# A change to a kernel

A Trainium2 kernel in Tile. Each change is traced through the code before it is run; then its result is given, and at the end why.

## The kernel

This version passes the check below. Parts that the changes do not touch are left out, as marked.

~~~python
from contextlib import ExitStack
import ml_dtypes
import numpy as np
import concourse.bacc as bacc
import concourse.bass as bass
import concourse.tile as tile
from concourse import mybir
from concourse._compat import with_exitstack
from concourse.bass_utils import run_bass_kernel_spmd
F32 = mybir.dt.float32
BF16 = mybir.dt.bfloat16
AF = mybir.ActivationFunctionType
ALU = mybir.AluOpType
AX = mybir.AxisListType
PSUM = bass.MemoryType.PSUM
P = 128
B, L = 32, 256
NT = B * L
CH = 512
NCH = NT // CH
DI, DS, DTR, DCONV = 256, 16, 8, 4
E = 8
H, HD = 16, 8
LH, NLAT = 4, 64
FF = 512
NEG = -1.0e30
SCALE = float(1.0 / np.sqrt(HD))
# ... lines 28 to 49 left out
def spaced(w, x):
    w = np.asarray(w)
    out = np.zeros((w.shape[0], 8, 16), np.float32)
    out[:, :, :HD] = w.reshape(w.shape[0], 2, 8, HD)[:, x]
    return out.reshape(w.shape[0], P)
def pack_inputs(i):
    mam, com, att, row, taps = (Packed() for _ in range(5))
# ... lines 57 to 99 left out
    att.add("wv", i[p + "qkv_w"][:, 2 * P :])
    row.add("bv", i[p + "qkv_b"][2 * P :].reshape(1, -1))
    att.add("rq", i[p + "rq_w"])
# ... lines 103 to 132 left out
def shape_constants():
    c = Packed()
    c.add("ident", np.eye(P, dtype=np.float32))
    c.add("center", np.eye(P, dtype=np.float32) - np.float32(1.0 / P))
    c.add("mean", np.full((P, 1), 1.0 / P, np.float32))
    c.add("mhalf", np.full((P, 4), -0.5, np.float32))
# ... lines 139 to 141 left out
    par = (feat[:, None] // 16) % 2 == np.arange(2)[None]
    c1.add("par", par.astype(np.float32))
    c1.add("ninth", (feat[:, None] % 16 == HD).astype(np.float32))
# ... lines 145 to 151 left out
    c1.add("lheads", (np.arange(32)[:, None] // HD == np.arange(LH)[None]).astype(np.float32))
    rv = np.zeros((P, 2, 32), np.float32)
    for pr in range(2):
        for j in range(2):
            h = 2 * pr + j
            rv[j * NLAT : (j + 1) * NLAT, pr, h * HD : (h + 1) * HD] = 1.0
    c1.add("rvmask", rv)
    half = HD // 2
    inv = np.float32(10000.0) ** (-np.arange(half, dtype=np.float32) * np.float32(2.0) / np.float32(HD))
    ang = (np.arange(L, dtype=np.float32)[:, None] * inv[None]).astype(np.float32)
# ... lines 162 to 165 left out
    c1.add("cosq", cos * SCALE)
    c1.add("sinq", sin * SCALE)
# ... lines 168 to 170 left out
    k = np.arange(L)[None]
    def add_mask(allowed, reps):
        return np.tile(np.where(allowed, 0.0, NEG), (1, reps))
    q1 = q + P
    first = (k < q)[:, :P]
    window = (k < q1) & (k >= q1 - P) & (k >= 1)
    lat = np.arange(NLAT)[None]
    kk, qq = np.arange(P)[:, None], np.arange(L)[None]
    before = np.where(qq < P, kk < qq, (kk >= qq - P) & (kk >= 1))
    masks = np.concatenate(
        [
            np.eye(P),
            add_mask(first, 4),
            add_mask(window, 2),
            add_mask(before, 2),
            add_mask((kk < qq)[:, :P], 4),
            add_mask((k <= q)[:, :P], 4),
            add_mask((kk <= qq)[:, :P], 4),
            add_mask(lat < q // 4, LH),
            add_mask(lat < q1 // 4, LH),
# ... lines 191 to 193 left out
    return c, c1, masks
@with_exitstack
def hybrid_kernel(ctx: ExitStack, tc, x_d, out_d, d, packs):
    nc = tc.nc
    mam, com, att, row, tap, cst, cst1 = (packs[k] for k in ("mam", "com", "att", "row", "tap", "cst", "cst1"))
    keep = ctx.enter_context(tc.tile_pool(name="keep", bufs=1))
    xs = [keep.tile([P, CH], F32, name=f"x{c}") for c in range(NCH)]
# ... lines 201 to 204 left out
    for c in range(NCH):
        nc.sync.dma_start(xs[c], x_d[:, c * CH : (c + 1) * CH])
    nc.scalar.dma_start(row_t, d["row"].partition_broadcast(P))
    late_t = {}
    def K(name):
        return cst.view(cst_t, name) if name in cst.at else cst1.view(late_t["cst1"], name)
    def W(name):
        return com.view(com_t, name) if name in com.at else att.view(late_t["att"], name)
    def R(name):
        s, _, w = row.at[name]
        return row_t[:, s : s + w]
    ident = K("ident")
    def two(ap):
        return ap.rearrange("p (b t) -> p b t", b=2)
    def spread_rstd(pool, ps, sq, eps):
        vps = ps.tile([P, CH], F32, tag="m", name="vps")
        for t in range(4):
            nc.tensor.matmul(vps[:, t : t + 1], sq[:, t * P : (t + 1) * P], K("mean"), start=True, stop=True)
        var = pool.tile([P, 4], F32, tag="ln_var", name="var")
        nc.vector.tensor_scalar_add(var, vps[:, 0:4], eps)
        rstd = pool.tile([P, 4], F32, tag="ln_rstd", name="rstd")
        nc.gpsimd.tensor_tensor(rstd, var, K("mhalf"), ALU.pow)
        rb = ps.tile([P, CH], F32, tag="m", name="rb")
        for t in range(4):
            nc.tensor.matmul(
                rb[:, t * P : (t + 1) * P], rstd[:, t : t + 1].to_broadcast([P, P]), ident, start=True, stop=True
            )
        return rb
    def norm(pool, ps, src):
        cps = ps.tile([P, CH], F32, tag="m", name="cps")
        nc.tensor.matmul(cps, K("center"), src, start=True, stop=True)
        sq = pool.tile([P, CH], F32, tag="ln_sq", name="sq")
        nc.scalar.activation(sq, cps, AF.Square)
# ... lines 238 to 243 stand in the diff
    with ExitStack() as ph:
        wp = ph.enter_context(tc.tile_pool(name="mw", bufs=1))
        p1 = ph.enter_context(tc.tile_pool(name="m1", bufs=1))
        ps = ph.enter_context(tc.tile_pool(name="mps", bufs=2, space=PSUM))
        mam_t = wp.tile([P, mam.n], F32, name="mam_t")
        nc.scalar.dma_start(mam_t, d["mam"])
        tap_t = p1.tile([P, tap.n], F32, name="tap_t")
        nc.scalar.dma_start(tap_t, d["tap"].partition_broadcast(P))
        nc.gpsimd.dma_start(com_t, d["com"])
        def M(name):
            return mam.view(mam_t, name)
        wconv, A = {}, {}
        for s in "fb":
            wconv[s] = wp.tile([P, DCONV, DI], F32, name="wconv" + s)
            at, _, w = tap.at[s]
# ... lines 259 to 262 left out
            nc.scalar.activation(ea.rearrange("p h n -> p (h n)"), M("A_log" + s), AF.Exp)
# ... lines 264 to 266 left out
        xnp = p1.tile([P, B, L + 2 * PAD], F32, name="xnp")
        nc.gpsimd.memset(xnp[:, :, 0:PAD], 0.0)
        nc.gpsimd.memset(xnp[:, :, L + PAD : L + 2 * PAD], 0.0)
        with tc.tile_pool(name="mln", bufs=3) as lp:
            for c in range(NCH):
                xin = lp.tile([P, CH], F32, tag="xin", name="xin")
                layernorm(lp, ps, xs[c], xin)
                nc.gpsimd.tensor_add(xs[c], xs[c], xin)
                xc, rb = norm(lp, ps, xin)
                t = lp.tile([P, CH], F32, tag="ln_t", name="t")
                nc.vector.scalar_tensor_tensor(t, xc, M("g"), rb, ALU.mult, ALU.mult)
                nc.vector.tensor_scalar_add(xnp[:, 2 * c : 2 * c + 2, PAD : PAD + L], two(t), M("b"))
        p2 = ph.enter_context(tc.tile_pool(name="m2", bufs=2))
        p3 = ph.enter_context(tc.tile_pool(name="m3", bufs=3))
        for c in range(NCH):
            bb = slice(2 * c, 2 * c + 2)
            act, gate = {}, {}
            for s in "fb":
                act[s] = p2.tile([P, 2, CH], F32, tag="act" + s, name="act" + s)
                gate[s] = p2.tile([P, 2, CH], F32, tag="gate" + s, name="gate" + s, bufs=1)
                for h in range(2):
                    ips = ps.tile([P, CH], F32, tag="m", name="ips")
                    for j in range(DCONV):
                        at = j if s == "f" else 2 * PAD - j
                        nc.tensor.matmul(
                            ips,
                            wconv[s][:, j, h * P : (h + 1) * P],
                            xnp[:, bb, at : at + L],
# ... lines 295 to 297 left out
                    nc.scalar.activation(act[s][:, h, :], ips, AF.Silu, bias=M("conv_b" + s)[:, h : h + 1])
                    zps = ps.tile([P, CH], F32, tag="m", name="zps")
                    nc.tensor.matmul(
                        zps,
                        M("in_w" + s)[:, DI + h * P : DI + (h + 1) * P],
                        xnp[:, bb, PAD : PAD + L],
# ... lines 304 to 308 left out
            for s in "fb":
# ... lines 310 to 315 left out
                nc.scalar.copy(xdbl, dps[0:NX, :])
                delta = p2.tile([P, 2, CH], F32, tag="delta", name="delta")
                du = p2.tile([P, 2, CH], F32, tag="du", name="du")
                for h in range(2):
                    tps = ps.tile([P, CH], F32, tag="m", name="tps")
                    nc.tensor.matmul(
                        tps, M("dtp" + s)[:, h * P : (h + 1) * P], xdbl[0:DTR, :], start=True, stop=True
                    )
                    bias = M("dtp_b" + s)[:, h : h + 1]
                    pos = p2.tile([P, CH], F32, tag="sp_pos", name="pos", bufs=1)
                    nc.scalar.activation(pos, tps, AF.Relu, bias=bias)
                    u = p2.tile([P, CH], F32, tag="sp_u", name="u", bufs=1)
                    nc.scalar.activation(u, tps, AF.Abs, bias=bias)
                    nc.scalar.activation(u, u, AF.Exp, scale=-1.0)
# ... lines 330 to 339 left out
                for n in range(DS):
                    bps = ps.tile([P, CH], F32, tag="bc", name="bps")
                    nc.tensor.matmul(
                        bps, ident[0:NX, DTR + n : DTR + n + 1].to_broadcast([NX, P]), xdbl, start=True, stop=True
                    )
                    bsb = p3.tile([P, CH], F32, tag="bsb", name="bsb")
                    nc.scalar.copy(bsb, bps)
                    cps = ps.tile([P, CH], F32, tag="cc", name="cps")
                    nc.tensor.matmul(
                        cps,
                        ident[0:NX, DTR + DS + n : DTR + DS + n + 1].to_broadcast([NX, P]),
# ... lines 351 to 354 left out
                    for h in range(2):
                        dA = p3.tile([P, CH], F32, tag="dA", name="dA")
                        nc.scalar.activation(dA, delta[:, h, :], AF.Exp, scale=A[s][:, h, n : n + 1])
                        dBu = p3.tile([P, CH], F32, tag="dBu", name="dBu")
                        nc.gpsimd.tensor_mul(dBu, du[:, h, :], bsb)
                        hs = p3.tile([P, CH], F32, tag="hs", name="hs")
                        for b in range(2):
                            cut = slice(b * L, (b + 1) * L)
                            views = [t[:, cut] if s == "f" else t[:, cut][:, ::-1] for t in (hs, dA, dBu)]
                            nc.vector.tensor_tensor_scan(*views, 0.0, ALU.mult, ALU.add)
                        nc.vector.tensor_mul(hs, hs, cps)
                        nc.tensor.matmul(yps[h], ident, hs, start=(n == 0), stop=(n == DS - 1))
                y = p2.tile([P, 2, CH], F32, tag="y", name="y", bufs=1)
                for h in range(2):
                    nc.vector.scalar_tensor_tensor(
                        y[:, h, :], act[s][:, h, :], M("D" + s)[:, h : h + 1], yps[h], ALU.mult, ALU.add
# ... lines 371 to 377 left out
                nc.scalar.copy(ydir[s], ops)
            pw = M("proj").rearrange("p (h o) -> p h o", h=2)
            pps = ps.tile([P, CH], F32, tag="m", name="pps")
            for h, s in enumerate("fb"):
                nc.tensor.matmul(pps, pw[:, h, :], ydir[s], start=(h == 0), stop=(h == 1))
            nc.vector.scalar_tensor_tensor(xs[c], pps, M("proj_b"), xs[c], ALU.add, ALU.add)
    late = ctx.enter_context(tc.tile_pool(name="late", bufs=1))
    late_t["cst1"] = late.tile([P, cst1.n], F32, name="cst1_t")
    late_t["att"] = late.tile([P, att.n], F32, name="att_t")
    mask_t = late.tile([P, d["masks"].shape[1]], BF16, name="mask_t")
    nc.sync.dma_start(late_t["cst1"], d["cst1"])
    nc.sync.dma_start(late_t["att"], d["att"])
    nc.sync.dma_start(mask_t, d["masks"])
    identb = mask_t[:, 0:P]
    pwf = late.tile([P, 3, P], F32, name="pwf")
    pwb = late.tile([P, 1], F32, name="pwb")
    rqbs = late.tile([32, 1], F32, name="rqbs")
    with tc.tile_pool(name="prep", bufs=1, space=PSUM) as pp:
# ... lines 396 to 400 left out
    nc.vector.tensor_scalar_mul(rqbs, W("rq_b"), SCALE)
    def route(pool, ps, src, weight, bias):
        lps = ps.tile([P, CH], F32, tag="m", name="lps")
        for t in range(4):
            nc.tensor.matmul(
                lps[:, t * E : (t + 1) * E], src[:, t * P : (t + 1) * P], weight, start=True, stop=True
            )
        def new(tag, shape=(P, 4, E)):
            return pool.tile(list(shape), F32, tag="rt_" + tag, name="rt_" + tag)
        def wide(ap):
            return ap.unsqueeze(2).to_broadcast([P, 4, E])
        rev = K("rev").rearrange("p (t e) -> p t e", t=4)
        l3 = lps[:, 0 : 4 * E].rearrange("p (t e) -> p t e", t=4)
        lg = new("lg")
        if bias is None:
            nc.vector.tensor_copy(lg, l3)
        else:
            nc.vector.tensor_add(lg, l3, bias.unsqueeze(1).to_broadcast([P, 4, E]))
        def best(v, tag):
            top = new("top" + tag, (P, 4))
            nc.vector.tensor_reduce(top, v, AX.X, ALU.max)
# ... lines 422 to 425 left out
            nc.vector.tensor_reduce(first, eq, AX.X, ALU.max)
# ... lines 427 to 431 left out
        nc.vector.scalar_tensor_tensor(rest, one1, -3.0e38, lg, ALU.mult, ALU.add)
# ... lines 433 to 436 left out
        nc.scalar.activation(th, gap, AF.Tanh, scale=0.5)
        w1, w2 = new("w1", (P, 4)), new("w2", (P, 4))
        nc.vector.tensor_scalar(w1, th, -0.5, 0.5, ALU.mult, ALU.add)
        nc.vector.tensor_scalar(w2, th, 0.5, 0.5, ALU.mult, ALU.add)
# ... lines 441 to 445 left out
    def spread_weight(ps, rw, e, bufs):
        wps = ps.tile([P, CH], F32, tag="w", name="wps", bufs=bufs)
        for t in range(4):
            nc.tensor.matmul(
                wps[:, t * P : (t + 1) * P], rw[:, t, e : e + 1].to_broadcast([P, P]), ident, start=True, stop=True
            )
        return wps
    def l0_ffn():
        with ExitStack() as ph:
            p2 = ph.enter_context(tc.tile_pool(name="f0", bufs=2))
            p3 = ph.enter_context(tc.tile_pool(name="f0b", bufs=3))
            ps = ph.enter_context(tc.tile_pool(name="f0ps", bufs=2, space=PSUM))
            exp_w = W("exp_w").rearrange("p (e o) -> p e o", e=E)
            for c in range(NCH):
                x = xs[c]
                xp = p2.tile([P, 2, L + 2], F32, tag="xp", name="xp")
                nc.gpsimd.memset(xp[:, :, 0:2], 0.0)
                xin = xp[:, :, 2 : L + 2]
                xc, rb = norm(p2, ps, x)
                nc.vector.tensor_mul(xin, two(xc), two(rb))
                cps = ps.tile([P, CH], F32, tag="e", name="cps")
                for j in range(3):
                    nc.tensor.matmul(cps, pwf[:, j, :], xp[:, :, j : j + L], start=(j == 0), stop=(j == 2))
                x1 = p2.tile([P, CH], F32, tag="x1", name="x1")
                nc.scalar.activation(x1, cps, AF.Silu, bias=pwb)
                nc.gpsimd.tensor_add(two(x1), two(x1), xin)
                rw = route(p2, ps, x1, W("rt0"), R("rt0_b"))
                comb = p2.tile([P, CH], F32, tag="comb", name="comb")
                for e in range(E):
                    eps = ps.tile([P, CH], F32, tag="e", name="eps")
                    nc.tensor.matmul(eps, exp_w[:, e, :], x1, start=True, stop=True)
                    ye = p3.tile([P, CH], F32, tag="ye", name="ye")
                    nc.scalar.activation(ye, eps, AF.Silu, bias=W("exp_b")[:, e : e + 1])
# ... lines 479 to 488 left out
                sq = p2.tile([P, CH], F32, tag="ln_sq", name="sq")
                nc.scalar.activation(sq, t, AF.Square)
                rr = spread_rstd(p2, ps, sq, 1e-6)
                hh = p2.tile([P, CH], F32, tag="hh", name="hh")
                nc.vector.scalar_tensor_tensor(hh, t, W("norm_w"), rr, ALU.mult, ALU.mult)
# ... lines 494 to 496 left out
                nc.scalar.activation(gl, dps[0:32, :], AF.Gelu, bias=W("ffd_b"))
# ... lines 498 to 501 left out
    def rnn():
        with ExitStack() as ph:
            p1 = ph.enter_context(tc.tile_pool(name="r1", bufs=1))
            p2 = ph.enter_context(tc.tile_pool(name="r2", bufs=2))
            ps = ph.enter_context(tc.tile_pool(name="rps", bufs=2, space=PSUM))
            xin = p1.tile([P, B, L], F32, name="xin")
            hs = p1.tile([P, L, B], F32, name="hs")
            for c in range(NCH):
                xc, rb = norm(p2, ps, xs[c])
                nc.vector.tensor_mul(xin[:, 2 * c : 2 * c + 2, :], two(xc), two(rb))
            G = CH // B
            for g in range(L // G):
                hps = ps.tile([P, G, B], F32, tag="h", name="hps")
                nc.tensor.matmul(
                    hps,
                    W("rnnB"),
                    xin[:, :, g * G : (g + 1) * G].rearrange("p b t -> p t b"),
                    start=True,
                    stop=False,
                    skip_group_check=True,
                )
                for j in range(G):
                    t = g * G + j
                    if t:
                        nc.tensor.matmul(
                            hps[:, j, :], W("rnnA"), hs[:, t - 1, :], start=False, stop=True, skip_group_check=True
                        )
                    nc.scalar.activation(hs[:, t, :], hps[:, j, :], AF.Tanh)
            for c in range(NCH):
                bb = slice(2 * c, 2 * c + 2)
                yps = ps.tile([P, CH], F32, tag="y", name="yps")
                nc.tensor.matmul(yps, W("rnnC"), hs[:, :, bb].rearrange("p t b -> p b t"), start=True, stop=True)
                o = p2.tile([P, CH], F32, tag="o", name="o")
                nc.vector.tensor_add(two(o), two(yps), xin[:, bb, :])
                xc, rb = norm(p2, ps, o)
# ... lines 537 to 599 stand in the diff
            for b in range(2):
# ... lines 601 to 682 stand in the diff
            v = pool.tile([P, H, 32], F32, name=f"vb{n}")
            nc.gpsimd.memset(v, 0.0)
            pair = v.rearrange("p (g i) f -> p g (i f)", i=2)
            for at in (HD, 32 + 16 + HD):
                nc.gpsimd.memset(pair[:, :, at : at + 1], 1.0)
            vbs.append(v)
        for n in range(4):
            m = pool.tile([P, 2 * P], F32, name=f"nm{n}")
            nc.gpsimd.memset(m, 0.0)
            nms.append(m)
        def of(c):
            k = 4 * (c % 2)
            return [vbs[k : k + 2], vbs[k + 2 : k + 4]], [nms[0:2], nms[2:4]]
        return of
    def project_values(ps, src, weight, bias, vb):
        for j in range(2):
            vps = ps.tile([P, CH], F32, tag="m", name="vps")
            nc.tensor.matmul(vps[:, 0:P], src[:, j * P : (j + 1) * P], weight, start=True, stop=True)
            flat = vb[j].rearrange("p h f -> p (h f)")
            diag = bass.AP(flat.tensor, flat.offset, [list(flat.ap[0]), [64, 8], [48, 2], [1, HD]])
            v3 = vps[:, 0:P].rearrange("p (g i f) -> p g i f", g=8, i=2)
            if bias is None:
                nc.vector.tensor_copy(diag, v3)
            else:
                nc.vector.tensor_add(diag, v3, bias.rearrange("p (g i f) -> p g i f", g=8, i=2))
    mo = P
    m_first, m_window, m_before, m_firstT, m_causal, m_causalT, m_lat = (
        mask_t[:, mo + n * 512 : mo + (n + 1) * 512] for n in range(7)
    )
    masks_a = (m_first, m_window, m_before, m_firstT)
    masks_b = (m_causal, m_causal[:, 0:L], m_causalT[:, 0:L], m_causalT)
    def l1_attn_a():
        with ExitStack() as ph:
            p1 = ph.enter_context(tc.tile_pool(name="a1", bufs=1))
            p2 = ph.enter_context(tc.tile_pool(name="a2", bufs=2))
# ... lines 718 to 780 stand in the diff
                        pool8[:, b, :, :].rearrange("p j l -> p (j l)"),
                        W("rkv")[:, 32:64],
                        start=True,
                        stop=True,
                    )
                    rv = p2.tile([P, 32], F32, tag="rv", name="rv")
                    nc.vector.scalar_tensor_tensor(rv, vps[:, 0:32], 0.25, R("rv_b"), ALU.mult, ALU.add)
                    rvb = p2.tile([P, 2, 32], F32, tag="rvb", name="rvb")
                    nc.gpsimd.tensor_mul(
                        rvb,
# ... lines 791 to 852 stand in the diff
            p2 = ph.enter_context(tc.tile_pool(name="c2", bufs=2))
# ... lines 854 to 868 stand in the diff
                            nc.vector.tensor_mul(two(dst), two(rps), K(tab).unsqueeze(1).to_broadcast([P, 2, L]))
                        if n == "q":
# ... lines 871 to 896 stand in the diff
            p3 = ph.enter_context(tc.tile_pool(name="g3", bufs=3))
            ps = ph.enter_context(tc.tile_pool(name="gps", bufs=2, space=PSUM))
            wp = ph.enter_context(tc.tile_pool(name="gw", bufs=1))
            gu, dn = [], []
            for e in range(E):
                gu.append(wp.tile([P, 2 * FF], F32, name=f"gu{e}"))
                dn.append(wp.tile([P, FF // P, P], F32, name=f"dn{e}"))
                nc.sync.dma_start(gu[e], d["gu"][:, e, :])
                nc.sync.dma_start(dn[e], d["dn"][:, e, :, :])
            for c in range(NCH):
                x = xs[c]
                xin = p2.tile([P, CH], F32, tag="xin", name="xin")
                layernorm(p2, ps, x, xin)
                xc, rb = norm(p2, ps, xin)
                xn = p2.tile([P, CH], F32, tag="xn", name="xn")
                nc.vector.scalar_tensor_tensor(xn, xc, W("f1_g"), rb, ALU.mult, ALU.mult)
# ... lines 913 to 915 left out
                def block(wg, wu, wd, xu, start, stop):
# ... lines 917 to 920 left out
                    s = p3.tile([P, CH], F32, tag="s", name="s")
                    nc.vector.tensor_scalar(s, g_ps, -10.0, 10.0, ALU.max, ALU.min)
                    nc.scalar.activation(s, s, AF.Silu)
                    hh = p3.tile([P, CH], F32, tag="hh", name="hh")
# ... lines 925 to 950 left out
def kernel(**inputs):
    i = {k: np.asarray(v) for k, v in inputs.items()}
    mam, com, att, row, tap, gu, dn = pack_inputs(i)
    cst, cst1, masks = shape_constants()
    arrays = {
# ... lines 956 to 965 left out
        "masks": np.ascontiguousarray(masks),
    }
    nc = bacc.Bacc("TRN2", target_bir_lowering=False, num_devices=1)
    d = {
        n: nc.dram_tensor(f"in_{n}", a.shape, BF16 if n == "masks" else F32, kind="ExternalInput").ap()
# ... lines 971 to 978 left out
    return np.ascontiguousarray(y.T).reshape(B, L, P)
~~~

## The check

Each version is built for the chip and then run in the instruction-level simulator with its race detector on. The run must end, and the outputs must be finite and agree with the reference within bounds. A version can fail by a data race, a semaphore race, a deadlock, NaN or inf, wrong values, a read of memory that it has not written, or a refusal by the build. The simulator fills memory that was never written with NaN and refuses most reads of bytes that still belong to an earlier tile. Tile gives a tile its slot at its first write; tiles of one tag take their slots in the order in which the code first writes them, while other ready work may be reordered; a deadlock over slots is found when the kernel is built. The race detector takes semaphore waits and drains, with what follows from them, as order. Queue order serves between TensorE's matmuls and transposes, except in the row-tile case below; on another engine it does not order a compute instruction's write after an earlier compute instruction's read, whatever the distance. It also counts as data races, when nothing orders them, two engines on one PSUM bank and 32-partition quadrant, reads included; two matmuls from different row tiles of one tiling mode into one bank and quadrant; and two Pool instructions in which different Q7 cores both read or both write the same 16 partitions, the cores being counted from each operand's start partition. A wait on an engine's compute instruction covers its earlier compute instructions. Most reads of SBUF or PSUM bytes last written under another tensor's name are refused, padding included.

## Change 1, to the kernel above

~~~diff
--- before.py
+++ after.py
@@ -238,6 +238,29 @@
         xc = pool.tile([P, CH], F32, tag="ln_xc", name="xc")
         nc.scalar.copy(xc, cps)
         return xc, spread_rstd(pool, ps, sq, 1e-5)
+    def layernorm_steps(pool, ps, src, out):
+        cps = ps.tile([P, CH], F32, tag="m", name="cps")
+        nc.tensor.matmul(cps, K("center"), src, start=True, stop=True)
+        sq = pool.tile([P, CH], F32, tag="ln_sq", name="sq", bufs=1)
+        nc.scalar.activation(sq, cps, AF.Square)
+        xc = pool.tile([P, CH], F32, tag="ln_xc", name="xc", bufs=1)
+        nc.scalar.copy(xc, cps)
+        yield
+        vps = ps.tile([P, CH], F32, tag="m", name="vps")
+        for t in range(4):
+            nc.tensor.matmul(vps[:, t : t + 1], sq[:, t * P : (t + 1) * P], K("mean"), start=True, stop=True)
+        var = pool.tile([P, 4], F32, tag="ln_var", name="var")
+        nc.vector.tensor_scalar_add(var, vps[:, 0:4], 1e-5)
+        rstd = pool.tile([P, 4], F32, tag="ln_rstd", name="rstd")
+        nc.gpsimd.tensor_tensor(rstd, var, K("mhalf"), ALU.pow)
+        yield
+        rb = ps.tile([P, CH], F32, tag="m", name="rb")
+        for t in range(4):
+            nc.tensor.matmul(
+                rb[:, t * P : (t + 1) * P], rstd[:, t : t + 1].to_broadcast([P, P]), ident, start=True, stop=True
+            )
+        nc.vector.tensor_mul(out, xc, rb)
+        yield
     def layernorm(pool, ps, src, out):
         xc, rb = norm(pool, ps, src)
         nc.vector.tensor_mul(out, xc, rb)
@@ -537,63 +560,83 @@
                 y = p2.tile([P, CH], F32, tag="yo", name="y")
                 nc.vector.scalar_tensor_tensor(y, xc, W("rnn_g"), rb, ALU.mult, ALU.mult)
                 nc.vector.scalar_tensor_tensor(xs[c], y, W("rnn_b"), xs[c], ALU.add, ALU.add)
-    def attend(pools, c, qT, kT, kb, qm, vbs, nms, masks, out):
+    def pipeline(make, every):
+        active, c, n = [], 0, 0
+        while c < NCH or active:
+            if c < NCH and n % every == 0:
+                active.append(make(c))
+                c += 1
+            n += 1
+            for g in list(active):
+                if next(g, "end") == "end":
+                    active.remove(g)
+    T = 4
+    def rows(r):
+        return slice(32 * r, 32 * r + 32)
+    def add_mask(o, m, start=False):
+        nc.tensor.matmul(o, identb, m, start=start, stop=not start, skip_group_check=True)
+    def halfmask(o, m, low):
+        o3 = o.rearrange("p (j k) -> p j k", j=2)
+        if m.shape[1] == CH:
+            add_mask(o, m)
+        else:
+            add_mask(o3[:, :, 0:P] if low else o3[:, :, P:L], m.rearrange("p (j k) -> p j k", j=2))
+    def by_parity(pool, src, tag):
+        t = pool.tile([P, 2, CH], F32, tag=tag, name=tag)
+        for j in range(2):
+            nc.vector.tensor_scalar_mul(t[:, j, :], src, K("par")[:, j : j + 1])
+        return t
+    def attend(pools, qT, kT, kb, values, nms, masks, out):
         p2, p3, ps = pools
         m_q0, m_q1, m_k0, m_k1 = masks
-        T = 4
-        def rows(r):
-            return slice(32 * r, 32 * r + 32)
-        def add_mask(o, m, start=False):
-            nc.tensor.matmul(o, identb, m, start=start, stop=not start, skip_group_check=True)
-        def halfmask(o, m, low):
-            o3 = o.rearrange("p (j k) -> p j k", j=2)
-            if m.shape[1] == CH:
-                add_mask(o, m)
-            else:
-                add_mask(o3[:, :, 0:P] if low else o3[:, :, P:L], m.rearrange("p (j k) -> p j k", j=2))
-        def bank(name):
-            return ps.tile([P, CH], F32, tag="s", name=name, bufs=4)
+        def bank(tag):
+            return ps.tile([P, CH], F32, tag=tag, name=tag, bufs=3 if tag == "s" else 2)
         for b in range(2):
             q0, q1 = slice(b * L, b * L + P), slice(b * L + P, (b + 1) * L)
             cut = slice(b * L, (b + 1) * L)
             n0, n1 = (t.rearrange("p (x h f) -> p x h f", x=2, h=8)[:, :, :, HD] for t in nms[b])
-            s0 = [bank("s0") for _ in range(T)]
-            for r in range(T):
-                add_mask(s0[r], m_q0, start=True)
-            for x in range(2):
-                for r in range(T):
-                    nc.tensor.matmul(
-                        s0[r][:, x * L : (x + 1) * L],
-                        qT[x][rows(r), q0],
-                        kb[x][rows(r), :, q0],
-                        start=False,
-                        stop=True,
-                        skip_group_check=True,
-                    )
-            for r in range(T):
-                nc.vector.tensor_reduce(
-                    n0[:, :, 2 * r : 2 * r + 2],
-                    s0[r].rearrange("p (x j k) -> p x j k", x=2, j=2),
-                    AX.X,
-                    ALU.max,
-                    negate=True,
-                )
-            for x in range(2):
-                s1 = [bank("s1") for _ in range(T)]
-                for r in range(T):
-                    nc.tensor.matmul(
-                        s1[r], qT[x][rows(r), q1], kb[x][rows(r), :, cut], start=True, stop=False, skip_group_check=True
-                    )
-                for r in range(T):
-                    halfmask(s1[r], m_q1, False)
-                for r in range(T):
+            for half in range(2):
+                for r in (2 * half, 2 * half + 1):
+                    s0 = bank("s")
+                    add_mask(s0, m_q0, start=True)
+                    for x in range(2):
+                        nc.tensor.matmul(
+                            s0[:, x * L : (x + 1) * L],
+                            qT[x][rows(r), q0],
+                            kb[x][rows(r), :, q0],
+                            start=False,
+                            stop=True,
+                            skip_group_check=True,
+                        )
                     nc.vector.tensor_reduce(
-                        n1[:, x, 2 * r : 2 * r + 2],
-                        s1[r].rearrange("p (j k) -> p j k", j=2),
+                        n0[:, :, 2 * r : 2 * r + 2],
+                        s0.rearrange("p (x j k) -> p x j k", x=2, j=2),
                         AX.X,
                         ALU.max,
                         negate=True,
                     )
+                yield
+            for x in range(2):
+                for half in range(2):
+                    for r in (2 * half, 2 * half + 1):
+                        s1 = bank("s")
+                        nc.tensor.matmul(
+                            s1,
+                            qT[x][rows(r), q1],
+                            kb[x][rows(r), :, cut],
+                            start=True,
+                            stop=False,
+                            skip_group_check=True,
+                        )
+                        halfmask(s1, m_q1, False)
+                        nc.vector.tensor_reduce(
+                            n1[:, x, 2 * r : 2 * r + 2],
+                            s1.rearrange("p (j k) -> p j k", j=2),
+                            AX.X,
+                            ALU.max,
+                            negate=True,
+                        )
+                    yield
         qb = []
         for x in range(2):
             nt = ps.tile([P, CH], F32, tag="m", name="nt")
@@ -601,82 +644,78 @@
                 for j in range(2):
                     at = b * L + j * P
                     nc.tensor.transpose(nt[:, at : at + P], nms[b][j][:, x * P : (x + 1) * P], ident)
-            t = p2.tile([P, 2, CH], F32, tag=f"qb{x}", name=f"qb{x}")
-            for j in range(2):
-                nc.vector.scalar_tensor_tensor(
-                    t[:, j, :], nt, K("par")[:, j : j + 1], qm[x][:, j, :], ALU.mult, ALU.add
-                )
-            qb.append(t)
-        av = [ps.tile([P, CH], F32, tag=f"av{x}", name=f"av{x}", bufs=1) for x in range(2)]
+            qn = p2.tile([P, CH], F32, tag="qn", name="qn", bufs=1)
+            nc.vector.tensor_add(qn, nt, qT[x])
+            qb.append(by_parity(p2, qn, f"qb{x}"))
+            yield
+        vbs = []
         for b in range(2):
-            k0, k1 = slice(b * L, b * L + P), slice(b * L + P, (b + 1) * L)
-            cut = slice(b * L, (b + 1) * L)
-            e0 = []
-            for x in range(2):
-                t0 = [bank("t0") for _ in range(T)]
-                for r in range(T):
-                    nc.tensor.matmul(
-                        t0[r], kT[x][rows(r), k0], qb[x][rows(r), :, cut], start=True, stop=False, skip_group_check=True
-                    )
-                for r in range(T):
-                    halfmask(t0[r], m_k0, True)
-                e = p3.tile([P, T, 2, L], F32, tag="e", name=f"e0{x}", bufs=4)
-                for r in range(T):
-                    nc.scalar.activation(e[:, r], t0[r].rearrange("p (j k) -> p j k", j=2), AF.Exp)
-                e0.append(e)
-            t1 = [bank("t1") for _ in range(T)]
-            for r in range(T):
-                add_mask(t1[r], m_k1, start=True)
-            for x in range(2):
-                for r in range(T):
-                    nc.tensor.matmul(
-                        t1[r][:, x * L : (x + 1) * L],
-                        kT[x][rows(r), k1],
-                        qb[x][rows(r), :, k1],
-                        start=False,
-                        stop=True,
-                        skip_group_check=True,
-                    )
-            e1 = p3.tile([P, T, 2, 2, P], F32, tag="e", name="e1", bufs=4)
-            for r in range(T):
-                nc.scalar.activation(e1[:, r], t1[r].rearrange("p (x j k) -> p x j k", x=2, j=2), AF.Exp)
-            for x in range(2):
-                for i in range(2):
-                    for r in range(T):
+            vbs.append(values(b))
+            yield
+        avs = []
+        for x in range(2):
+            av = ps.tile([P, CH], F32, tag="av", name="av", bufs=1)
+            e1 = p3.tile([P, T, 2, 2, P], F32, tag="e", name="e1", bufs=3)
+            for half in range(2):
+                for r in (2 * half, 2 * half + 1):
+                    t1 = bank("t")
+                    add_mask(t1, m_k1, start=True)
+                    for b in range(2):
+                        k1 = slice(b * L + P, (b + 1) * L)
                         nc.tensor.matmul(
-                            av[x][rows(r), cut],
-                            vbs[b][0][:, 8 * x + 2 * r + i, :],
-                            e0[x][:, r, i, :],
-                            start=(i == 0),
+                            t1[:, b * L : (b + 1) * L],
+                            kT[x][rows(r), k1],
+                            qb[x][rows(r), :, k1],
+                            start=False,
+                            stop=True,
+                            skip_group_check=True,
+                        )
+                    nc.scalar.activation(e1[:, r], t1.rearrange("p (b j k) -> p b j k", b=2, j=2), AF.Exp)
+                yield
+            for b in range(2):
+                k0, cut = slice(b * L, b * L + P), slice(b * L, (b + 1) * L)
+                e0 = p3.tile([P, T, 2, L], F32, tag="e", name="e0", bufs=3)
+                for half in range(2):
+                    for r in (2 * half, 2 * half + 1):
+                        t0 = bank("t")
+                        nc.tensor.matmul(
+                            t0,
+                            kT[x][rows(r), k0],
+                            qb[x][rows(r), :, cut],
+                            start=True,
                             stop=False,
                             skip_group_check=True,
-                            tile_position=(0, 32 * r),
                         )
-                for i in range(2):
-                    for r in range(T):
-                        nc.tensor.matmul(
-                            av[x][rows(r), k1],
-                            vbs[b][1][:, 8 * x + 2 * r + i, :],
-                            e1[:, r, x, i, :],
-                            start=False,
-                            stop=(i == 1),
-                            skip_group_check=True,
-                            tile_position=(0, 32 * r),
-                        )
-        avs = []
-        for x in range(2):
+                        halfmask(t0, m_k0, True)
+                        nc.scalar.activation(e0[:, r], t0.rearrange("p (j k) -> p j k", j=2), AF.Exp)
+                    yield
+                for j in range(2):
+                    for i in range(2):
+                        for r in range(T):
+                            nc.tensor.matmul(
+                                av[rows(r), b * L + j * P : (b + 1) * L],
+                                vbs[b][j][:, 8 * x + 2 * r + i, :],
+                                e0[:, r, i, :] if j == 0 else e1[:, r, b, i, :],
+                                start=(i == 0 and j == 0),
+                                stop=(i == 1 and j == 1),
+                                skip_group_check=True,
+                                tile_position=(0, 32 * r),
+                            )
             t = p2.tile([P, CH], F32, tag=f"avs{x}", name=f"avs{x}", bufs=1)
-            nc.scalar.copy(t, av[x])
+            nc.scalar.copy(t, av)
             avs.append(t)
+            yield
         dps = ps.tile([P, CH], F32, tag="m", name="dps")
         for x in range(2):
             nc.tensor.matmul(dps, K(f"den{x}"), avs[x], start=(x == 0), stop=(x == 1))
         rden = p2.tile([P, CH], F32, tag="rden", name="rden", bufs=1)
         nc.vector.reciprocal(rden, dps)
+        yield
         ops = ps.tile([P, CH], F32, tag="m", name="ops")
         for x in range(2):
             nc.tensor.matmul(ops, K(f"pack{x}"), avs[x], start=(x == 0), stop=(x == 1))
         nc.vector.tensor_mul(out, ops, rden)
+        yield
     def attention_buffers(pool):
         vbs, nms = [], []
         for n in range(8):
@@ -718,63 +757,37 @@
             p3 = ph.enter_context(tc.tile_pool(name="a3", bufs=2))
             ps = ph.enter_context(tc.tile_pool(name="aps", bufs=2, space=PSUM))
             buffers = attention_buffers(p1)
-            bq, bk = p1.tile([P, 2, 3], F32, name="bq"), p1.tile([P, 2, 3], F32, name="bk")
-            sq = p1.tile([P, 2], F32, name="sq")
-            par = K("par")
-            nc.vector.tensor_scalar_mul(sq, par, SCALE)
+            bq, bk = p1.tile([P, 2], F32, name="bq"), p1.tile([P, 2], F32, name="bk")
             for y in range(2):
-                nc.vector.tensor_scalar_mul(bq[:, y, 0:1], W(f"abq{y}"), SCALE)
-                nc.vector.tensor_add(bk[:, y, 0:1], W(f"abk{y}"), K("ninth"))
-                for t in (bq, bk):
-                    nc.vector.tensor_scalar_mul(t[:, y, 1:3], par, t[:, y, 0:1])
-            for c in range(NCH):
-                x = xs[c]
-                xin = p2.tile([P, CH], F32, tag="xin", name="xin")
-                layernorm(p2, ps, x, xin)
-                qT, kT, kb, qm = [], [], [], []
-                for y in range(2):
-                    for n, full, half, bias in (("q", qT, qm, bq), ("k", kT, kb, bk)):
-                        pps = ps.tile([P, CH], F32, tag="m", name="pps")
-                        nc.tensor.matmul(pps, W(f"a{n}{y}"), xin, start=True, stop=True)
-                        t = p2.tile([P, CH], F32, tag=f"{n}T{y}", name=f"{n}T{y}", bufs=1 if n == "q" else 2)
-                        nc.scalar.activation(
-                            t, pps, AF.Identity, bias=bias[:, y, 0:1], scale=SCALE if n == "q" else 1.0
-                        )
-                        full.append(t)
-                        t = p2.tile([P, 2, CH], F32, tag=f"{n}h{y}", name=f"{n}h{y}", bufs=1)
-                        for j in range(2):
-                            by = (sq if n == "q" else par)[:, j : j + 1]
-                            nc.vector.tensor_scalar(t[:, j, :], pps, by, bias[:, y, 1 + j : 2 + j], ALU.mult, ALU.add)
-                        half.append(t)
+                nc.vector.tensor_scalar_mul(bq[:, y : y + 1], W(f"abq{y}"), SCALE)
+                nc.vector.tensor_add(bk[:, y : y + 1], W(f"abk{y}"), K("ninth"))
+            def latents(xin, lat):
                 pool4 = p2.tile([P, 2 * NLAT], F32, tag="pool4", name="pool4")
                 nc.vector.tensor_reduce(pool4, xin.rearrange("p (l f) -> p l f", f=4), AX.X, ALU.add)
                 pool8 = p2.tile([P, 2, 2, NLAT], F32, tag="pool8", name="pool8")
                 nc.gpsimd.tensor_copy(
                     pool8, pool4.rearrange("p (b l) -> p b l", b=2).unsqueeze(2).to_broadcast([P, 2, 2, NLAT])
                 )
+                rps = ps.tile([P, CH], F32, tag="m", name="rps")
+                nc.tensor.matmul(rps[0:32, :], W("rq"), xin, start=True, stop=True)
+                rq = p2.tile([32, CH], F32, tag="rq", name="rq", bufs=1)
+                nc.scalar.activation(rq, rps[0:32, :], AF.Identity, bias=rqbs, scale=SCALE)
+                yield
                 kps = ps.tile([P, CH], F32, tag="m", name="kps")
                 nc.tensor.matmul(kps[0:32, 0 : 2 * NLAT], W("rkv")[:, 0:32], pool4, start=True, stop=True)
                 rk = p2.tile([32, 2 * NLAT], F32, tag="rk", name="rk")
                 nc.scalar.activation(rk, kps[0:32, 0 : 2 * NLAT], AF.Identity, bias=W("rk_b"), scale=0.25)
-                rps = ps.tile([P, CH], F32, tag="m", name="rps")
-                nc.tensor.matmul(rps[0:32, :], W("rq"), xin, start=True, stop=True)
-                rq = p2.tile([32, CH], F32, tag="rq", name="rq", bufs=1)
-                nc.scalar.activation(rq, rps[0:32, :], AF.Identity, bias=rqbs, scale=SCALE)
-                local = p2.tile([P, CH], F32, tag="local", name="local")
-                lat = p2.tile([32, CH], F32, tag="lat", name="lat", bufs=1)
-                vbs, nms = buffers(c)
+                rkbs, rvbs = [], []
                 for b in range(2):
-                    project_values(ps, xin[:, b * L : (b + 1) * L], W("wv"), R("bv"), vbs[b])
-                attend((p2, p3, ps), c, qT, kT, kb, qm, vbs, nms, masks_a, local)
-                for b in range(2):
-                    cut = slice(b * L, (b + 1) * L)
-                    nc.gpsimd.memset(local[:, b * L : b * L + 1], 0.0)
                     rkb = p2.tile([32, LH, NLAT], F32, tag="rkb", name="rkb")
                     nc.gpsimd.tensor_mul(
                         rkb,
                         rk[:, b * NLAT : (b + 1) * NLAT].unsqueeze(1).to_broadcast([32, LH, NLAT]),
                         K("lheads").unsqueeze(2).to_broadcast([32, LH, NLAT]),
                     )
+                    rkbs.append(rkb)
+                yield
+                for b in range(2):
                     vps = ps.tile([P, CH], F32, tag="m", name="vps")
                     nc.tensor.matmul(
                         vps[:, 0:32],
@@ -791,62 +804,116 @@
                         rv.unsqueeze(1).to_broadcast([P, 2, 32]),
                         K("rvmask").rearrange("p (a f) -> p a f", a=2),
                     )
-                    sps = ps.tile([P, CH], F32, tag="s", name="sps", bufs=4)
+                    rvbs.append(rvb)
+                yield
+                def spread(ap):
+                    return ap.unsqueeze(2).to_broadcast([P, 2 * LH, NLAT])
+                prs, pts = [], []
+                for b in range(2):
+                    sps = ps.tile([P, CH], F32, tag="m", name="sps")
                     nc.tensor.matmul(sps, identb, m_lat, start=True, stop=False)
                     for j in range(2):
                         nc.tensor.matmul(
                             sps[:, j * L : (j + 1) * L],
                             rq[:, b * L + j * P : b * L + (j + 1) * P],
-                            rkb,
+                            rkbs[b],
                             start=False,
                             stop=(j == 1),
                         )
                     s3 = sps.rearrange("p (g l) -> p g l", l=NLAT)
                     nmax = p2.tile([P, 2 * LH], F32, tag="lnmax", name="nmax")
                     nc.vector.tensor_reduce(nmax, s3, AX.X, ALU.max, negate=True)
-                    pr = p2.tile([P, 2 * LH, NLAT], F32, tag="lpr", name="pr", bufs=1)
-                    def spread(ap):
-                        return ap.unsqueeze(2).to_broadcast([P, 2 * LH, NLAT])
+                    pr = p2.tile([P, 2 * LH, NLAT], F32, tag="lpr", name="pr")
                     nc.vector.tensor_add(pr, s3, spread(nmax))
                     nc.scalar.activation(pr, pr, AF.Exp)
+                    prs.append(pr)
+                    yield
+                for b in range(2):
+                    pr = prs[b]
                     den = p2.tile([P, 2 * LH], F32, tag="lden", name="den")
                     nc.vector.tensor_reduce(den, pr, AX.X, ALU.add)
                     nc.vector.reciprocal(den, den)
                     nc.gpsimd.tensor_mul(pr, pr, spread(den))
-                    tps = ps.tile([P, 2, L], F32, tag="s", name="tps", bufs=4)
+                    yield
+                for b in range(2):
+                    tps = ps.tile([P, 2, L], F32, tag="m", name="tps")
                     for j in range(2):
                         for a in range(2):
                             g = j * LH + 2 * a
                             nc.tensor.transpose(
                                 tps[:, a, j * P : (j + 1) * P],
-                                pr[:, g : g + 2, :].rearrange("p g l -> p (g l)"),
+                                prs[b][:, g : g + 2, :].rearrange("p g l -> p (g l)"),
                                 ident,
                             )
-                    pt = p2.tile([P, 2, L], F32, tag="lpt", name="pt", bufs=1)
-                    nc.vector.tensor_copy(pt, tps)
-                    lps = ps.tile([P, CH], F32, tag="m", name="lps")
+                    pt = p2.tile([P, 2, L], F32, tag="lpt", name="pt")
+                    nc.scalar.copy(pt, tps)
+                    pts.append(pt)
+                    yield
+                lps = ps.tile([P, CH], F32, tag="m", name="lps")
+                for b in range(2):
                     for a in range(2):
                         nc.tensor.matmul(
-                            lps[0:32, 0:L], rvb[:, a, :], pt[:, a, :], start=(a == 0), stop=(a == 1)
+                            lps[0:32, b * L : (b + 1) * L],
+                            rvbs[b][:, a, :],
+                            pts[b][:, a, :],
+                            start=(a == 0),
+                            stop=(a == 1),
                         )
-                    nc.scalar.copy(lat[:, cut], lps[0:32, 0:L])
-                    nc.gpsimd.memset(lat[:, b * L : b * L + 4], 0.0)
+                nc.scalar.copy(lat, lps[0:32, :])
+                nc.gpsimd.memset(two(lat)[:, :, 0:4], 0.0)
+                yield
+            def chunk(c):
+                x = xs[c]
+                xin = p2.tile([P, CH], F32, tag="xin", name="xin", bufs=3)
+                yield from layernorm_steps(p2, ps, x, xin)
+                qT, kT, kb = [], [], []
+                for y in range(2):
+                    for n, full, bias in (("q", qT, bq), ("k", kT, bk)):
+                        pps = ps.tile([P, CH], F32, tag="m", name="pps")
+                        nc.tensor.matmul(pps, W(f"a{n}{y}"), xin, start=True, stop=True)
+                        t = p2.tile([P, CH], F32, tag=f"{n}T{y}", name=f"{n}T{y}", bufs=2 if n == "q" else 3)
+                        nc.scalar.activation(
+                            t, pps, AF.Identity, bias=bias[:, y : y + 1], scale=SCALE if n == "q" else 1.0
+                        )
+                        full.append(t)
+                        if n == "k":
+                            kb.append(by_parity(p2, t, f"kb{y}"))
+                        yield
+                local = p2.tile([P, CH], F32, tag="local", name="local", bufs=1)
+                lat = p2.tile([32, CH], F32, tag="lat", name="lat", bufs=1)
+                side = latents(xin, lat)
+                vbs, nms = buffers(c)
+                def values(b):
+                    project_values(ps, xin[:, b * L : (b + 1) * L], W("wv"), R("bv"), vbs[b])
+                    return vbs[b]
+                for k, _ in enumerate(attend((p2, p3, ps), qT, kT, kb, values, nms, masks_a, local)):
+                    if k > 14:
+                        next(side, None)
+                    yield
+                for _ in side:
+                    yield
+                nc.gpsimd.memset(two(local)[:, :, 0:1], 0.0)
                 rps = ps.tile([P, CH], F32, tag="m", name="rps")
                 nc.tensor.matmul(rps, W("rout"), lat, start=True, stop=True)
                 rem = p2.tile([P, CH], F32, tag="rem", name="rem", bufs=1)
                 nc.scalar.activation(rem, rps, AF.Identity, bias=W("rout_b"))
+                yield
                 gps = ps.tile([P, CH], F32, tag="m", name="gps")
                 nc.tensor.matmul(gps, W("gl"), local, start=True, stop=False)
                 nc.tensor.matmul(gps, W("gr"), rem, start=False, stop=True)
                 gt = p2.tile([P, CH], F32, tag="gt", name="gt", bufs=1)
                 nc.scalar.activation(gt, gps, AF.Tanh, scale=0.5)
+                nc.gpsimd.tensor_sub(local, local, rem)
+                yield
                 nc.vector.tensor_scalar(gt, gt, 0.5, 0.5, ALU.mult, ALU.add)
-                nc.gpsimd.tensor_sub(local, local, rem)
                 nc.vector.tensor_mul(gt, gt, local)
-                nc.gpsimd.tensor_add(gt, gt, rem)
+                nc.vector.tensor_add(gt, gt, rem)
+                yield
                 ops = ps.tile([P, CH], F32, tag="m", name="ops")
                 nc.tensor.matmul(ops, W("aout"), gt, start=True, stop=True)
                 nc.vector.scalar_tensor_tensor(x, ops, W("aout_b"), x, ALU.add, ALU.add)
+                yield
+            pipeline(chunk, 16)
     def l1_attn_b():
         with ExitStack() as ph:
             p1 = ph.enter_context(tc.tile_pool(name="c1", bufs=1))
@@ -854,15 +921,15 @@
             p3 = ph.enter_context(tc.tile_pool(name="c3", bufs=2))
             ps = ph.enter_context(tc.tile_pool(name="cps", bufs=2, space=PSUM))
             buffers = attention_buffers(p1)
-            for c in range(NCH):
+            def chunk(c):
                 x = xs[c]
-                xin = p2.tile([P, CH], F32, tag="xin", name="xin")
-                layernorm(p2, ps, x, xin)
-                rot = {}
-                for n in "qk":
-                    for y in range(2):
-                        t = p2.tile([P, CH], F32, tag=f"rot{n}{y}", name=f"rot{n}{y}")
-                        u = p2.tile([P, CH], F32, tag="rot2", name="u", bufs=1)
+                xin = p2.tile([P, CH], F32, tag="xin", name="xin", bufs=3)
+                yield from layernorm_steps(p2, ps, x, xin)
+                rot, kb = {}, []
+                for y in range(2):
+                    for n in "qk":
+                        t = p2.tile([P, CH], F32, tag=f"rot{n}{y}", name=f"rot{n}{y}", bufs=2 if n == "q" else 3)
+                        u = p2.tile([P, CH], F32, tag="rot2", name="u")
                         for w, tab, dst in ((f"W{n}{y}", "cos" + n, t), (f"W{n}s{y}", "sin" + n, u)):
                             rps = ps.tile([P, CH], F32, tag="m", name="rps")
                             nc.tensor.matmul(rps, W(w), xin, start=True, stop=True)
@@ -871,26 +938,22 @@
                             nc.gpsimd.tensor_add(t, t, u)
                         else:
                             nc.vector.scalar_tensor_tensor(t, u, K("ninth"), t, ALU.add, ALU.add)
-                        half = p2.tile([P, 2, CH], F32, tag=f"half{n}{y}", name=f"half{n}{y}", bufs=1)
-                        for j in range(2):
-                            nc.scalar.activation(half[:, j, :], t, AF.Copy, scale=K("par")[:, j : j + 1])
-                        rot[n, y], rot[n, "half", y] = t, half
+                            kb.append(by_parity(p2, t, f"kb{y}"))
+                        rot[n, y] = t
+                        yield
                 o = p2.tile([P, CH], F32, tag="o", name="o")
                 vbs, nms = buffers(c)
-                for b in range(2):
+                def values(b):
                     project_values(ps, xin[:, b * L : (b + 1) * L], W("Wv"), None, vbs[b])
-                attend(
-                    (p2, p3, ps),
-                    c,
-                    *([rot[(*k, y)] for y in range(2)] for k in (("q",), ("k",), ("k", "half"), ("q", "half"))),
-                    vbs,
-                    nms,
-                    masks_b,
-                    o,
+                    return vbs[b]
+                yield from attend(
+                    (p2, p3, ps), *([rot[n, y] for y in range(2)] for n in "qk"), kb, values, nms, masks_b, o
                 )
                 ops = ps.tile([P, CH], F32, tag="m", name="ops")
                 nc.tensor.matmul(ops, W("Wo"), o, start=True, stop=True)
                 nc.vector.tensor_add(x, x, ops)
+                yield
+            pipeline(chunk, 16)
     def l1_ffn(last):
         with ExitStack() as ph:
             p2 = ph.enter_context(tc.tile_pool(name="g2", bufs=2))
~~~

### Trace

1. Hunks in order.
 - New `layernorm_steps`: PSUM tag `m`; SBUF `ln_sq`, `ln_xc` (`bufs=1`), `ln_var`, `ln_rstd`; three yields.
 - New `pipeline` and `by_parity`; `T`, `rows`, `add_mask`, `halfmask` move out of `attend`. `attend` becomes a generator with PSUM tags `s` (3), `t` (2), `av` (1) and `m` (2). `qm` and `vbs` become `qn` and `values(b)`.
 - Second half of `attend`: `qb` from `qn`; `e1` indexed (r, b, j); `e` has 3 buffers; one `av` per x.
 - `l1_attn_a`: biases are [P,2]; `latents` is a side generator; `sps`, `tps` move to `m`; `chunk(c)` runs under `pipeline(chunk, 16)`.
 - `l1_attn_b`: `chunk(c)` likewise; `half…` replaced by `kb`; `rotk` has 3 buffers, `rot2` 2.

2. Count the sections of one chunk in `l1_attn_a`. The norm takes positions 0–2 and the four projections 3–6. `attend` yields 2+4 per b, so scores are 7–18. `qb` is 19–20 and `values` 21–22. Each x has two `t1` halves, two b times two `t0` halves and one copy, 7 in all: x=0 at 23–29, x=1 at 30–36. `dps` is 37 and `ops` 38. That is 32 yields of `attend`. The tail is 39–42, and 43 ends.

3. The side generator: `if k > 14` first fires at k=15, position 22. Its yields are rq, rkb, rvb, two `pr`, two `den`, two `tps` and one `lat`: 10, at positions 22–31. k reaches 31, so `for _ in side` finds it finished. `lat` is complete before `W("rout")` reads it at 39.

4. `if c < NCH and n % every == 0` starts chunk c at n=16c. The first trip runs alone until n=16. In the middle, chunk c at position p runs beside c+1 at p−16 and c+2 at p−32. The last chunk starts at n=240, and `or active` drains it.

5. Does chunk c+1 overwrite `nms` too early, since `nms[0:2], nms[2:4]` are shared by all chunks? Chunk c writes them at 7–18 and transposes them at 19 and 20. Chunk c+1 first writes at c's position 23. In code order the reads precede the overwrite, and Tile adds the wait for these long-lived tiles. No clash.

6. `vbs` uses `k = 4 * (c % 2)`. Chunk c writes at 21–22 and reads until 36. Chunk c+2 writes at 53, after c has ended. The ones columns come from the initial memset, and `diag` still writes only the first HD columns of each pattern.

7. Rotating tags, life against reuse:
 - `xin`: written at 2, last read at 22; three slots.
 - `qT`: 3–20; c+2 writes at 35, two slots.
 - `kT0`: 4 to 28, `kT1`: 6 to 35; c+2 at 36 and 38, and three slots exist.
 - `kb`: until 18; two slots.
 - `qb`: 19–36; c+1 writes at 35 into the other slot, c+2 at 51.
 - One-slot tags: `ln_xc` 0–2 then 16; `rq` 22–26 then 38; `avs0` 29–38 then 45; `lat` 31–39 then 47; `local` 38–41 then 54; `rem` 39–41 then 55.
 - `rkb`, `rvb`, `lpr`, `lpt`: two tiles per chunk, two slots, consumed by 26, 31, 30, 31; the next chunk comes at 39, 40, 41, 45.

8. Tag `e`: `e1` is written from 23 and read to the end of x. `e0` for b=0 is 25–27; the `av` matmuls that read it stand before the first write of `e0` for b=1 in section 27. Three tiles, three slots. The fourth tile, `e1` of x=1 at 30, takes a slot whose readers end by 29.

9. Could slots deadlock? Every `m`, `s` and `t` tile is written and read inside one section; `av` lives 27–29 and 34–36, and c+1's at 43. Each tile's predecessor in its slot has all its readers earlier in the code. Since tags take slots in code order, every wait points backwards in the code, so no cycle forms.

10. PSUM space: m 2 + s 3 + t 2 + av 1 = 8 banks, all eight. The former set was m 2, s 4, av0 and av1, also 8. Attention b uses the same tags.

11. Accumulation. As the Trainium skill's PSUM page states, a start clears bits over the bank and the quadrants written, not data. In `av`, `start=(i == 0 and j == 0)` fires for b=0 and again for b=1; the b=0 group is complete by then and its columns are not written again. Row 32r's quadrant has its own start. `lps` in `latents` does the same over b, safely. `t1` starts with a full mask over 512 columns, then adds for two b.

12. Row tiles: `s0`, `s1`, `t0`, `t1` banks each see one r only, plus the 128-row mask matmul. Both x, or both b, use the same r. Bank reuse waits on the VectorE or ScalarE reader, which itself waited for TensorE. `av` uses column tiles in distinct quadrants.

13. Indices. `t1` is now laid out (b, j, 128). `m_k1` is `m_firstT` or `m_causalT`, built with 4 equal repeats, so swapping x for b changes nothing. The `av` target `b * L + j * P : (b + 1) * L` is 256 wide for j=0 against `e0[:, r, i, :]`, and 128 for j=1 against `e1[:, r, b, i, :]`. All 512 columns of the four quadrants are written before `nc.scalar.copy(t, av)`.

14. Arithmetic: formerly `qb` was nt·par + qm with qm = par·(scaled q + bias). Now it is (nt + qT)·par, the same sum. `kb` is par times t, with the `ninth` term included as before: by the bias in a, by the scalar_tensor_tensor before `by_parity` in b. `tensor_add(qn, nt, qT[x])` has one PSUM input, which VectorE allows.

15. Engines: Pool touches only SBUF (`pool8`, `rkb`, `rvb`, `pr`, memsets, `local`). `two(lat)[:, :, 0:4]` covers columns 0–3 of each batch, as the two memsets did. The moved `tensor_add(gt, gt, rem)` is SBUF on VectorE. `lat` and `local` are written whole before those memsets.

16. SBUF in a, per partition: `xin` +2 KiB, `ln` −4, `qT` +4, `kT` +4, `qh`/`kh` −16, `kb` +16, `qn` +2, `local` −2, `lpr` and `lpt` +4, `e` −8: net about +2 KiB. Attention b falls by about 2 KiB. The packed weights' widths are left out, so the total cannot be formed; this remains a small risk.

17. Attention b: 3 + 4 + 32 + 1 sections. `rotk1` is read to 35 and c+2 writes it at 38, with three slots; `o` is written at 38 and read at 39. `u` is consumed in its section.

18. Weighing: no fault follows from the printed lines. The riskiest new access is chunk c+1's write to the shared `nms`, closed by `pipeline(chunk, 16)`, which puts it at position 23, after the transposes at 19 and 20. The remaining doubt is the 2 KiB growth in SBUF. The forecast is a pass.

Verdict before the run: it passes the check (chance of passing: 81 in 100).

### Result

The version passed the check. It also gave the right result on a Trainium2 chip.

## Why change 1 passed

A near version produced NaN or inf:

~~~text
NonfiniteError: rden_23562 has 128 nonfinite elements, 0.1953125%
~~~

From that version to this one:

~~~diff
--- before.py
+++ after.py
@@ -656,32 +656,4 @@
         for x in range(2):
             av = ps.tile([P, CH], F32, tag="av", name="av", bufs=1)
-            for b in range(2):
-                k0, cut = slice(b * L, b * L + P), slice(b * L, (b + 1) * L)
-                e0 = p3.tile([P, T, 2, L], F32, tag="e", name="e0", bufs=3)
-                for half in range(2):
-                    for r in (2 * half, 2 * half + 1):
-                        t0 = bank("t")
-                        nc.tensor.matmul(
-                            t0,
-                            kT[x][rows(r), k0],
-                            qb[x][rows(r), :, cut],
-                            start=True,
-                            stop=False,
-                            skip_group_check=True,
-                        )
-                        halfmask(t0, m_k0, True)
-                        nc.scalar.activation(e0[:, r], t0.rearrange("p (j k) -> p j k", j=2), AF.Exp)
-                    yield
-                for i in range(2):
-                    for r in range(T):
-                        nc.tensor.matmul(
-                            av[rows(r), cut],
-                            vbs[b][0][:, 8 * x + 2 * r + i, :],
-                            e0[:, r, i, :],
-                            start=(i == 0),
-                            stop=False,
-                            skip_group_check=True,
-                            tile_position=(0, 32 * r),
-                        )
             e1 = p3.tile([P, T, 2, 2, P], F32, tag="e", name="e1", bufs=3)
             for half in range(2):
@@ -702,15 +674,32 @@
                 yield
             for b in range(2):
-                for i in range(2):
-                    for r in range(T):
+                k0, cut = slice(b * L, b * L + P), slice(b * L, (b + 1) * L)
+                e0 = p3.tile([P, T, 2, L], F32, tag="e", name="e0", bufs=3)
+                for half in range(2):
+                    for r in (2 * half, 2 * half + 1):
+                        t0 = bank("t")
                         nc.tensor.matmul(
-                            av[rows(r), b * L + P : (b + 1) * L],
-                            vbs[b][1][:, 8 * x + 2 * r + i, :],
-                            e1[:, r, b, i, :],
-                            start=False,
-                            stop=(i == 1),
+                            t0,
+                            kT[x][rows(r), k0],
+                            qb[x][rows(r), :, cut],
+                            start=True,
+                            stop=False,
                             skip_group_check=True,
-                            tile_position=(0, 32 * r),
                         )
+                        halfmask(t0, m_k0, True)
+                        nc.scalar.activation(e0[:, r], t0.rearrange("p (j k) -> p j k", j=2), AF.Exp)
+                    yield
+                for j in range(2):
+                    for i in range(2):
+                        for r in range(T):
+                            nc.tensor.matmul(
+                                av[rows(r), b * L + j * P : (b + 1) * L],
+                                vbs[b][j][:, 8 * x + 2 * r + i, :],
+                                e0[:, r, i, :] if j == 0 else e1[:, r, b, i, :],
+                                start=(i == 0 and j == 0),
+                                stop=(i == 1 and j == 1),
+                                skip_group_check=True,
+                                tile_position=(0, 32 * r),
+                            )
             t = p2.tile([P, CH], F32, tag=f"avs{x}", name=f"avs{x}", bufs=1)
             nc.scalar.copy(t, av)
~~~

The easiest place to break is the accumulation in `av`, one bank per x holding both batches. Rule (PSUM page): a start clears the written bits of the whole bank on the quadrants it writes, and a matmul without start overwrites where the bit is clear.

The passing version runs both `j` for one b before the next b, with `start=(i == 0 and j == 0)`. Batch 0 is finished when batch 1's start clears the bits.

The near version ran the `e0` matmuls for b=0 and b=1, each with `start=(i == 0)`, and only then the `e1` matmuls with `start=False`. Batch 1's start had cleared batch 0's bits, so the first `e1` matmul into `b * L + P : (b + 1) * L` at b=0 replaced the `e0` sum. Batch 1 kept its bits.

Under `masks_a`, query 128 has no allowed key in the second half (`(kk < qq)`), while its maximum comes from the first half. Its remaining terms are exp of about -1e30, so the denominator is 0 and `nc.vector.reciprocal(rden, dps)` gives inf. That is one column: 128 of 128 × 512 elements is 0.1953125%, as printed. The message names only `rden`; the column is likely.

The kernel before the change was protected because its b loop enclosed both the `e0` and `e1` matmuls.

The trace in hindsight. The forecast was right. Step 11 decided it: "the b=0 group is complete by then and its columns are not written again" is the condition that the near version breaks. Step 18 ranked the shared `nms` as riskiest, which steps 4 and 5 close.

One small false number: step 7's "`qb`: 19–36". The last read is in the `t0` matmuls of x=1, b=1, at 35; section 36 holds only `av` work. Two slots still suffice.

The other counts hold on recount: 32 `attend` yields, 10 side yields, 8 banks, about +2 KiB in a and -2 KiB in b. Step 16's space doubt rested on left-out widths, and the result settles it.

To carry over. When matmul groups sharing a PSUM bank and quadrant are reordered, check that no group's start falls between another group's start and its last accumulating matmul, even if their columns are disjoint.
